# A change to a kernel

A Trainium2 kernel in Tile for eight cores. Each change is traced through the code before it is run; then its result is given, and at the end why.

## The inputs

From the reference program:

~~~python
kernel_name = 'mk_adj_ffn_d1_adj_r2_ceccd5'
~~~

The reference program's inputs, by name, type and shape, before any split over the cores:

~~~text
x: bfloat16 [16, 512, 128]
adj: bfloat16 [16, 512, 512]
L0_gnn_weight: bfloat16 [128, 128]
L0_gnn_bias: bfloat16 [128]
L0_ffn_Wr: bfloat16 [128, 8]
L0_ffn_br: bfloat16 [8]
L0_ffn_ln_g: bfloat16 [8, 128]
L0_ffn_ln_b: bfloat16 [8, 128]
L0_ffn_W1: bfloat16 [8, 128, 512]
L0_ffn_b1: bfloat16 [8, 512]
L0_ffn_W2: bfloat16 [8, 512, 128]
L0_ffn_b2: bfloat16 [8, 128]
~~~

## The kernel

This version passes the check below.

~~~python
import contextlib
import ml_dtypes
import numpy as np
import concourse.bass as bass
import concourse.tile as tile
from concourse import mybir
from concourse.replica_groups import get_cc_xor_peer_info
BF = mybir.dt.bfloat16
F32 = mybir.dt.float32
ALU = mybir.AluOpType
ACTF = mybir.ActivationFunctionType
ENG = mybir.EngineType
EPS = 1e-5
E, D, H, NT, NB = 8, 128, 512, 4, 2
def input_shard_spec():
    ax = ("core_a", "core_b", "hbm")
    return {"x": (ax, None, None), "adj": (ax, None, None)}
def kernel(tc, ins, outs):
    nc = tc.nc
    ins = {k: v[tuple(slice(None) for _ in v.shape)] for k, v in ins.items()}
    x, adj, out = ins["x"], ins["adj"], outs[0][:, :, :]
    c_np = np.zeros((128, 256), dtype=np.float32)
    c_np[:, :128] = np.eye(128)
    c_np[:, 128:] = np.eye(128)
    c_np[127, 128:] = -1.0
    c_np[:, 255] = 0.0
    c_d = nc.inline_tensor(c_np.astype(ml_dtypes.bfloat16), name="const_c")
    with contextlib.ExitStack() as st:
        cp = st.enter_context(tc.sbuf_pool(name="cp", bufs=1))
        wk = st.enter_context(tc.sbuf_pool(name="wk", bufs=2))
        hp = st.enter_context(tc.sbuf_pool(name="hp", bufs=4))
        psX = st.enter_context(tc.psum_pool(name="psX", bufs=1))
        psZ = st.enter_context(tc.psum_pool(name="psZ", bufs=1))
        psH = st.enter_context(tc.psum_pool(name="psH", bufs=2))
        psY = st.enter_context(tc.psum_pool(name="psY", bufs=2))
        def T(name, shape, dt=BF):
            return cp.tile(shape, dt, name=name)
        xA = [T(f"xA{b}", [128, NT, D]) for b in range(NB)]
        adjT = [T(f"adjT{b}", [128, NT, 512]) for b in range(NB)]
        xT = [T(f"xT{b}", [128, 1, 512]) for b in range(NB)]
        W, Wr, WT = T("W", [128, D]), T("Wr", [128, E]), T("WT", [128, D])
        cst_c = T("cst_c", [128, 256])
        ident, Mc = cst_c[:, 0:128], cst_c[:, 128:256]
        pack, packT = T("pack", [128, 128]), T("packT", [128, 33])
        selr = T("selr", [128, 128])
        brb = T("brb", [128, E])
        W1, W2 = T("W1", [128, E, H]), T("W2", [128, E, NT, D])
        b1z, b2 = T("b1z", [128, E, H]), T("b2", [E, D])
        L, W1f = T("L", [128, E, 128]), T("W1f", [128, E, NT, D])
        wwh, wwl, cst = T("wwh", [128, E]), T("wwl", [128, E]), T("cst", [128, 16], F32)
        ones = T("ones", [128, 512])
        epst = T("epst", [128, 2], F32)
        xn0 = [T(f"xn0_{b}", [128, NT, D]) for b in range(NB)]
        xn = [T(f"xn{b}", [128, NT, D]) for b in range(NB)]
        zT = [T(f"zT{b}", [128, NT, 128]) for b in range(NB)]
        xnT = [T(f"xnT{b}", [128, 512]) for b in range(NB)]
        G = [T(f"G{b}", [128, NT, E], F32) for b in range(NB)]
        Gb = [T(f"Gb{b}", [128, NT, E]) for b in range(NB)]
        GT = [T(f"GT{b}", [E, 512]) for b in range(NB)]
        acc = [T(f"acc{b}", [128, NT, D], F32) for b in range(NB)]
        pieces = [(0, 0, 4), (1, 0, 2), (1, 2, 2)]
        fin = [T(f"fin{i}", [128, n, D]) for i, (b, t0, n) in enumerate(pieces)]
        recv = [T(f"recv{i}", [128, 7, n, D]) for i, (b, t0, n) in enumerate(pieces)]
        mv1 = [T(f"mv1_{b}", [128, NT, 2], F32) for b in range(NB)]
        mv2 = [T(f"mv2_{b}", [128, NT, 2], F32) for b in range(NB)]
        r1 = [T(f"r1_{b}", [128, NT], F32) for b in range(NB)]
        ru = [T(f"ru_{b}", [128, NT, 2], F32) for b in range(NB)]
        V, P, A, PE = nc.vector, nc.gpsimd, nc.scalar, nc.tensor
        man = tc.manual_schedule(engines={ENG.PE, ENG.Activation, ENG.DVE, ENG.Pool, ENG.SP})
        man.__enter__()
        w1v = ins["L0_ffn_W1"].rearrange("e d h -> d e h")
        w2v = ins["L0_ffn_W2"].rearrange("e (c p) d -> p e c d", c=NT)
        P.memset(pack[:], 0.0)
        nc.sync.dma_start(out=xA[0][:], in_=x[0].rearrange("(t p) d -> p t d", p=128))
        nc.sync.dma_start_transpose(out=adjT[0][:], in_=adj[0])
        nc.sync.dma_start_transpose(out=xT[0][:], in_=x[0])
        nc.scalar.dma_start(out=W[:], in_=ins["L0_gnn_weight"][:, :])
        nc.scalar.dma_start(out=Wr[:], in_=ins["L0_ffn_Wr"][:, :])
        nc.scalar.dma_start(out=cst_c[:], in_=c_d[:])
        nc.scalar.dma_start(out=W1[:, 0:2], in_=w1v[:, 0:2])
        P.dma_start(out=pack[32:33], in_=ins["L0_gnn_bias"][None, :])
        P.dma_start(out=pack[0:8], in_=ins["L0_ffn_ln_g"][:, :])
        P.dma_start(out=pack[8:16], in_=ins["L0_ffn_ln_b"][:, :])
        P.memset(b1z[96:128].bitcast(F32), 0.0)
        nc.sync.dma_start(out=b1z[127:128], in_=ins["L0_ffn_b1"][None, :, :])
        nc.sync.dma_start(out=W1[:, 2:4], in_=w1v[:, 2:4])
        nc.sync.dma_start(out=W2[:, 0:2], in_=w2v[:, 0:2])
        nc.sync.dma_start(out=xA[1][:], in_=x[1].rearrange("(t p) d -> p t d", p=128))
        nc.sync.dma_start_transpose(out=adjT[1][:], in_=adj[1])
        nc.sync.dma_start(out=W1[:, 4:6], in_=w1v[:, 4:6])
        nc.sync.dma_start_transpose(out=xT[1][:], in_=x[1])
        nc.sync.dma_start(out=W2[:, 2:4], in_=w2v[:, 2:4])
        nc.sync.dma_start(out=W1[:, 6:8], in_=w1v[:, 6:8])
        nc.sync.dma_start(out=W2[:, 4:8], in_=w2v[:, 4:8])
        P.dma_start(out=brb[:], in_=ins["L0_ffn_br"][None, :].broadcast_to([128, E]))
        P.dma_start(out=b2[:], in_=ins["L0_ffn_b2"][:, :])
        mhalf = T("mhalf", [128, NT, 2], F32)
        V.memset(ones[:], 1.0)
        V.memset(mhalf[:], -0.5)
        V.memset(epst[:, 0:1], EPS)
        V.memset(epst[:, 1:2], EPS * EPS)
        V.memset(selr[:], 0.0)
        V.memset(selr[32:33], 1.0)
        for b in range(NB):
            V.memset(xn[b][:, :, 127:128], 1.0)
        warm = T("warm", [128, 2], F32)
        A.activation(warm[:], epst[:], ACTF.Abs_reciprocal_sqrt)
        def junk(n, cols=512):
            jp = psY.tile([128, 512], F32, name="jp", tag="py")
            for _ in range(n):
                PE.matmul(jp[:, 0:cols], lhsT=ones[:, 0:128], rhs=ones[:, 0:cols], start=True, stop=True)
        def bn(mv, src, ts):
            s6 = wk.tile([128, NT, 6], F32, name="s6")
            for t in ts:
                V.bn_stats(s6[:, t], src(t))
            for t in ts:
                V.bn_aggr(mv[:, t], s6[:, t])
        def ln1_apply(b, eng, ts=range(NT)):
            for t in ts:
                eng.tensor_scalar(xn0[b][:, t], xA[b][:, t], mv1[b][:, t, 0:1], r1[b][:, t : t + 1],
                                  op0=ALU.subtract, op1=ALU.mult)
        def adj_cols(b, m, t0, nt):
            return adjT[b][:, m, :].rearrange("p (q t) -> p t q", t=NT)[:, t0 : t0 + nt]
        def x_cols(b):
            return xT[b][:, 0, :].rearrange("p (q t) -> p t q", t=NT)
        def gnn_mm(b, gps, t0, nt):
            xTv = x_cols(b)
            PE.matmul(gps, lhsT=selr[:], rhs=pack[:].unsqueeze(1).broadcast_to([128, nt, D]), start=True, stop=False,
                      skip_group_check=True)
            for t in range(nt):
                PE.matmul(gps[:, t], lhsT=xTv[:, t0 + t], rhs=ident, start=False, stop=False, skip_group_check=True)
            for t in range(nt):
                PE.matmul(gps[:, t], lhsT=zT[b][:, t0 + t], rhs=W[:], start=False, stop=True, skip_group_check=True)
        def lg_mm(b, lg):
            xTv = x_cols(b)
            for t in range(NT):
                PE.matmul(lg[:, t], lhsT=zT[b][:, t], rhs=wwh[:], start=True, stop=False)
                PE.matmul(lg[:, t], lhsT=zT[b][:, t], rhs=wwl[:], start=False, stop=False)
                PE.matmul(lg[:, t], lhsT=xTv[:, t], rhs=Wr[:], start=False, stop=True)
        def ln2_apply(b, src, ts):
            for t in ts:
                V.tensor_scalar(xn[b][:, t, 0:127], src(t)[:, 0:127], mv2[b][:, t, 0:1], ru[b][:, t, 1:2],
                                op0=ALU.subtract, op1=ALU.mult)
        def xn_tr(b, tp, ts):
            for k, t in enumerate(ts):
                PE.transpose(tp[:, k * 128 : (k + 1) * 128], xn[b][:, t, :], ident)
        def routing(b, lg):
            sh = [128, NT, E]
            rl, t1, rl2, rl3, rl4 = (wk.tile(sh, F32, name=f"rl{k}") for k in range(5))
            V.tensor_tensor(rl[:], lg[:], cst[:, 8:16].unsqueeze(1).broadcast_to(sh), op=ALU.add)
            V.tensor_tensor(t1[:], cst[:, 0:8].unsqueeze(1).broadcast_to(sh), mv2[b][:, :, 0:1].broadcast_to(sh), op=ALU.mult)
            yield
            V.tensor_tensor(rl2[:], rl[:], t1[:], op=ALU.subtract)
            yield
            V.tensor_tensor(rl3[:], rl2[:], ru[b][:, :, 0:1].broadcast_to(sh), op=ALU.mult)
            yield
            V.tensor_tensor(rl4[:], rl3[:], brb[:].unsqueeze(1).broadcast_to(sh), op=ALU.add)
            yield
            m8 = wk.tile([128, NT, 8], F32, name="m8")
            for t in range(NT):
                V.max(m8[:, t], rl4[:, t])
            yield
            d12, th = wk.tile([128, NT, 1], F32, name="d12"), wk.tile([128, NT, 1], F32, name="th")
            V.tensor_tensor(d12[:], m8[:, :, 0:1], m8[:, :, 1:2], op=ALU.subtract)
            e1, e2, ep, em, g0 = (wk.tile(sh, F32, name=f"e{k}") for k in range(5))
            for k, ek in ((0, e1), (1, e2)):
                V.tensor_tensor(ek[:], rl4[:], m8[:, :, k : k + 1].broadcast_to(sh), op=ALU.is_equal)
            yield
            A.activation(th[:], d12[:], ACTF.Tanh, scale=0.5)
            V.tensor_tensor(ep[:], e1[:], e2[:], op=ALU.add)
            V.tensor_tensor(em[:], e1[:], e2[:], op=ALU.subtract)
            yield
            V.tensor_tensor(g0[:], em[:], th[:].broadcast_to(sh), op=ALU.mult)
            yield
            g1 = wk.tile(sh, F32, name="g1")
            V.tensor_tensor(g1[:], g0[:], ep[:], op=ALU.add)
            yield
            V.tensor_scalar(G[b][:], g1[:], 0.5, None, op0=ALU.mult)
            V.tensor_scalar(Gb[b][:], g1[:], 0.5, None, op0=ALU.mult)
        def gate_T(b):
            gtp = psZ.tile([E, 512], BF, name="gtp", tag="pz")
            for t in range(NT):
                PE.transpose(gtp[:, t * 128 : (t + 1) * 128], Gb[b][:, t, :], ident)
            V.tensor_copy(GT[b][:], gtp[:])
        def b2_acc(b):
            b2p = psZ.tile([128, NT, D], F32, name="b2p", tag="pz")
            for t in range(NT):
                PE.matmul(b2p[:, t], lhsT=GT[b][:, t * 128 : (t + 1) * 128], rhs=b2[:], start=True, stop=True)
            V.tensor_tensor(acc[b][:], b2p[:], acc[b][:], op=ALU.add)
        def fold_mm(e, pool=None, tag="py"):
            ps = (pool or psY).tile([128, H], F32, name="fps", tag=tag)
            PE.matmul(ps[:], lhsT=L[:, e, :], rhs=W1[:, e, :], start=True, stop=True)
            return ps
        def fold_ev(e, eng, ps):
            wf = W1f[:, e].rearrange("p c q -> p (c q)")
            (A.copy if eng is A else V.tensor_copy)(wf, ps[:])
            P.tensor_tensor(wf[96:128], wf[96:128], b1z[96:128, e], op=ALU.add)
        def mk_L(e, k):
            P.tensor_tensor(L[:, e : e + k], Mc.unsqueeze(1).broadcast_to([128, k, 128]),
                            packT[:, e : e + k].unsqueeze(2).broadcast_to([128, k, 128]), op=ALU.mult)
            P.tensor_copy(L[:, e : e + k, 127], packT[:, 8 + e : 8 + e + k])
        hs = {}
        def Hs(b, e, g):
            hps = psH.tile([128, NT, 256], F32, name="hps", tag="ph")
            for c in range(NT):
                PE.matmul(hps[:, c], lhsT=W1f[:, e, c], rhs=xnT[b][:, g * 256 : (g + 1) * 256], start=True, stop=True)
            h = hp.tile([128, NT, 256], BF, name="h")
            A.activation(h[:], hps[:], ACTF.Gelu)
            hs[b, e, g] = h
        def Ys(b, e, g):
            h = hs.pop((b, e, g))
            yp = psY.tile([128, 2, D], F32, name="yp", tag="py")
            for t in range(2):
                for c in range(NT):
                    PE.matmul(yp[:, t], lhsT=h[:, c, t * 128 : (t + 1) * 128], rhs=W2[:, e, c],
                              start=(c == 0), stop=(c == NT - 1))
            return yp
        def comb(b, e, g, yp):
            for t in range(2):
                tt = 2 * g + t
                if e == E - 1:
                    dst = fin[0][:, tt] if b == 0 else fin[1 + g][:, t]
                else:
                    dst = acc[b][:, tt]
                V.scalar_tensor_tensor(dst, yp[:, t], G[b][:, tt, e : e + 1], acc[b][:, tt], op0=ALU.mult, op1=ALU.add)
        steps = [(0, e, g) for e in range(E) for g in range(2)]
        steps += [(1, e, g) for g in range(2) for e in range(E)]
        bn(mv1[0], lambda t: xA[0][:, t], range(NT))
        A.activation(r1[0][:], mv1[0][:, :, 1], ACTF.Abs_reciprocal_sqrt, bias=epst[:, 0:1])
        ln1_apply(0, V)
        junk(9)
        wtp = psX.tile([128, 128], BF, name="wtp", tag="px")
        pkT = psZ.tile([128, 128], BF, name="pkT", tag="pz")
        PE.transpose(pkT[:], pack[:], ident)
        A.copy(packT[:], pkT[:, 0:33])
        PE.transpose(wtp[:], W[:], ident)
        A.copy(WT[:], wtp[:])
        mk_L(0, 1)
        mk_L(1, 1)
        mk_L(2, 2)
        zps = []
        for g in range(2):
            zp = psH.tile([128, NT, 256], F32, name=f"zp{g}", tag="ph")
            zps.append(zp)
            for m in range(NT):
                PE.matmul(zp[:, 0], lhsT=xn0[0][:, m], rhs=adj_cols(0, m, 2 * g, 2), start=(m == 0), stop=(m == NT - 1))
        V.tensor_copy(zT[0][:, 0:2], zps[0][:, 0].rearrange("p (t q) -> p t q", q=128))
        A.copy(zT[0][:, 2:4], zps[1][:, 0].rearrange("p (t q) -> p t q", q=128))
        gp0 = psX.tile([128, NT, D], F32, name="gp", tag="px")
        gp1 = psZ.tile([128, NT, D], F32, name="gp1", tag="pz")
        lg0 = gp1[:, 2, 0 : NT * E].rearrange("p (t e) -> p t e", e=E)
        wwp = psY.tile([128, 32], F32, name="wwp", tag="py")
        PE.matmul(wwp[:, 0:8], lhsT=WT[:], rhs=Wr[:], start=True, stop=True)
        PE.matmul(wwp[:, 8:16], lhsT=ones[:, 0:128], rhs=Wr[:], start=True, stop=True)
        PE.matmul(wwp[:, 16:24], lhsT=packT[:, 32:33].broadcast_to([128, 128]), rhs=Wr[:], start=True, stop=True)
        V.tensor_copy(wwh[:], wwp[:, 0:8])
        V.tensor_copy(cst[:], wwp[:, 8:24])
        V.tensor_tensor(wwl[:], wwp[:, 0:8], wwh[:], op=ALU.subtract)
        gnn_mm(0, gp0[:, 0:2], 0, 2)
        f0 = fold_mm(0)
        gnn_mm(0, gp1[:, 0:2], 2, 2)
        lg_mm(0, lg0)
        f1 = fold_mm(1)
        fold_ev(0, A, f0)
        gsrc = lambda t: (gp0[:, t] if t < 2 else gp1[:, t - 2])
        def u_of(ts):
            A.activation(ru[0][:, ts[0] : ts[1] + 1, 1], mv2[0][:, ts[0] : ts[1] + 1, 1], ACTF.Abs_reciprocal_sqrt,
                         bias=epst[:, 1:2], scale=1.0 + EPS)
        bn(mv2[0], gsrc, (0, 1))
        u_of((0, 1))
        fold_ev(1, A, f1)
        f2 = fold_mm(2)
        bn(mv2[0], gsrc, (2, 3))
        u_of((2, 3))
        A.activation(ru[0][:, :, 0], mv2[0][:, :, 1], ACTF.Abs_reciprocal_sqrt, bias=epst[:, 0:1])
        mk_L(4, 2)
        mk_L(6, 2)
        A.activation(warm[:], epst[:], ACTF.Gelu)
        fold_ev(2, A, f2)
        rt = routing(0, lg0)
        tp = psH.tile([128, 2, 1024], BF, name="tp", tag="ph")
        junk(2)
        ln2_apply(0, gsrc, (0, 1, 2))
        xn_tr(0, tp[:, 0], (0, 1))
        junk(1)
        V.tensor_copy(xnT[0][:, 0:256], tp[:, 0, 0:256])
        ln2_apply(0, gsrc, (3,))
        next(rt)
        Hs(*steps[0])
        xn_tr(0, tp[:, 1], (2, 3))
        next(rt)
        V.tensor_copy(acc[0][:, 0:2], gp0[:, 0:2])
        V.tensor_copy(xnT[0][:, 256:512], tp[:, 1, 0:256])
        f3 = fold_mm(3)
        A.copy(acc[0][:, 2:4], gp1[:, 0:2])
        fold_ev(3, A, f3)
        s6b = wk.tile([128, NT, 6], F32, name="s6b")
        for t in range(3):
            next(rt)
            V.bn_stats(s6b[:, t], xA[1][:, t])
        next(rt)
        next(rt)
        V.bn_stats(s6b[:, 3], xA[1][:, 3])
        next(rt)
        Hs(*steps[1])
        V.bn_aggr(mv1[1][:, 0], s6b[:, 0])
        V.bn_aggr(mv1[1][:, 1], s6b[:, 1])
        next(rt)
        V.bn_aggr(mv1[1][:, 2], s6b[:, 2])
        V.bn_aggr(mv1[1][:, 3], s6b[:, 3])
        for _ in rt:
            pass
        s1 = {}
        def weave(i):
            fm = {1: (4, psX, "px"), 2: (5, psZ, "pz"), 5: (6, psY, "py"), 9: (7, psZ, "pz")}.get(i)
            if fm:
                s1["f", fm[0]] = fold_mm(*fm)
            if i == 0:
                ve = wk.tile([128, NT], F32, name="ve")
                P.tensor_scalar(ve[:], mv1[1][:, :, 1], EPS, None, op0=ALU.add)
                P.tensor_tensor(r1[1][:], ve[:], mhalf[:, :, 0], op=ALU.pow)
                ln1_apply(1, P, (0, 1))
            if i == 1:
                ln1_apply(1, P, (2, 3))
            if i == 2:
                fold_ev(4, V, s1["f", 4])
            if i == 3:
                fold_ev(5, A, s1["f", 5])
            if i == 5:
                fold_ev(6, V, s1["f", 6])
            if i in (4, 5):
                if i == 4:
                    s1["zp"] = psZ.tile([128, NT, 128], F32, name="zp1", tag="pz")
                for m in ((0, 1) if i == 4 else (2, 3)):
                    PE.matmul(s1["zp"][:], lhsT=xn0[1][:, m], rhs=adj_cols(1, m, 0, NT), start=(m == 0), stop=(m == NT - 1))
                if i == 5:
                    A.copy(zT[1][:], s1["zp"][:])
            if i == 6:
                s1["gp"] = psX.tile([128, NT, D], F32, name="gp", tag="px")
                gnn_mm(1, s1["gp"][:], 0, NT)
                s1["lg"] = psZ.tile([128, NT, E], F32, name="lg", tag="pz")
                lg_mm(1, s1["lg"])
                bn(mv2[1], lambda t: s1["gp"][:, t], range(NT))
                vv = wk.tile([128, NT, 2], F32, name="vv")
                P.tensor_scalar(vv[:, :, 1], mv2[1][:, :, 1], 1.0 + EPS, EPS * EPS, op0=ALU.mult, op1=ALU.add)
                P.tensor_tensor(ru[1][:, :, 1], vv[:, :, 1], mhalf[:, :, 1], op=ALU.pow)
                P.tensor_scalar(vv[:, :, 0], mv2[1][:, :, 1], EPS, None, op0=ALU.add)
                P.tensor_tensor(ru[1][:, :, 0], vv[:, :, 0], mhalf[:, :, 0], op=ALU.pow)
            if i == 7:
                s1["rt"] = routing(1, s1["lg"][:])
                next(s1["rt"])
            if i in (8, 9, 14, 15):
                t = {8: 0, 9: 1, 14: 2, 15: 3}[i]
                ln2_apply(1, lambda t: s1["gp"][:, t], (t,))
            if i == 9:
                fold_ev(7, V, s1["f", 7])
            if i in (10, 16):
                g = i // 16
                tp = psZ.tile([128, 256], BF, name=f"tp1{g}", tag="pz")
                xn_tr(1, tp, (2 * g, 2 * g + 1))
                V.tensor_copy(xnT[1][:, g * 256 : (g + 1) * 256], tp[:])
            if i == 9:
                for k in range(3):
                    P.memset(recv[k][:].bitcast(F32), 0.0)
            if 8 <= i <= 14:
                next(s1["rt"], None)
            if i == 15:
                for _ in s1["rt"]:
                    pass
            if i == 11:
                gate_T(0)
            if i == 12:
                b2_acc(0)
            if i == 13:
                A.copy(acc[1][:], s1["gp"][:])
            if i == 18:
                gate_T(1)
            if i == 19:
                b2_acc(1)
        n = len(steps)
        for i in range(n):
            if i + 2 < n:
                Hs(*steps[i + 2])
            yp = Ys(*steps[i])
            comb(*steps[i], yp)
            weave(i)
        man.__exit__(None, None, None)
        ov = out.rearrange("(r b) (p t) d -> b p r t d", b=NB, t=NT)
        with tc.collective(replica_groups=[list(range(8))], shared_outs=[r[:] for r in recv], sems=3) as cc:
            for i, (b, t0, nt) in enumerate(pieces):
                for arm in tc.SwitchCoreId([ENG.Pool], n=512):
                    rank = arm.logical % 8
                    if rank != 0:
                        peer = get_cc_xor_peer_info(arm.logical, rank, node_id_4=arm.node_id_4)
                        cc.remote_dma(recv[i][:, rank - 1], fin[i][:], remote_sem=cc.sems[i], pid=peer.peer_pid,
                                      routing_id=peer.peer_routing_id, dma_engine_mask=peer.peer_dma_mask)
                    else:
                        tot = 0
                        cc.wait_entry_barrier(synchronizes=[recv[i][:]])
                        for r in range(1, 8):
                            pr = get_cc_xor_peer_info(arm.logical, r, node_id_4=arm.node_id_4)
                            tot += bin(pr.peer_dma_mask).count("1")
                        cc.wait_inc(cc.sems[i], tot, acquire=[recv[i][:]])
                nc.sync.dma_start(out=ov[b][:, 0, t0 : t0 + nt, :], in_=fin[i][:])
                nc.sync.dma_start(out=ov[b][:, 1:8, t0 : t0 + nt, :].rearrange("p r t d -> p r (t d)"),
                                  in_=recv[i][:].rearrange("p r t d -> p r (t d)"))
~~~

## The check

Each version is built for the chip and then run in the instruction-level simulator with its race detector on. The run must end, and the outputs must be finite and agree with the reference within bounds. A version can fail by a data race, a semaphore race, a deadlock, NaN or inf, wrong values, a read of memory that it has not written, or a refusal by the build. The simulator fills memory that was never written with NaN and refuses most reads of bytes that still belong to an earlier tile. Tile gives a tile its slot at its first write; tiles of one tag take their slots in the order in which the code first writes them, while other ready work may be reordered; a deadlock over slots is found when the kernel is built.

## Change 1, to the kernel above

~~~diff
--- before.py
+++ after.py
@@ -36,6 +36,8 @@
         def T(name, shape, dt=BF):
             return cp.tile(shape, dt, name=name)
         xA = [T(f"xA{b}", [128, NT, D]) for b in range(NB)]
+        xB1, xb1, biasb = T("xB1", [128, NT, D]), T("xb1", [128, NT, D], F32), T("biasb", [128, D])
+        b1s, selb = T("b1s", [E, H]), T("selb", [E, E, 128])
         adjT = [T(f"adjT{b}", [128, NT, 512]) for b in range(NB)]
         xT = [T(f"xT{b}", [128, 1, 512]) for b in range(NB)]
         W, Wr, WT = T("W", [128, D]), T("Wr", [128, E]), T("WT", [128, D])
@@ -45,7 +47,7 @@
         selr = T("selr", [128, 128])
         brb = T("brb", [128, E])
         W1, W2 = T("W1", [128, E, H]), T("W2", [128, E, NT, D])
-        b1z, b2 = T("b1z", [128, E, H]), T("b2", [E, D])
+        b1z, B32 = T("b1z", [128, E, H]), T("B32", [NT * E, NT, D])
         L, W1f = T("L", [128, E, 128]), T("W1f", [128, E, NT, D])
         wwh, wwl, cst = T("wwh", [128, E]), T("wwl", [128, E]), T("cst", [128, 16], F32)
         ones = T("ones", [128, 512])
@@ -56,7 +58,7 @@
         xnT = [T(f"xnT{b}", [128, 512]) for b in range(NB)]
         G = [T(f"G{b}", [128, NT, E], F32) for b in range(NB)]
         Gb = [T(f"Gb{b}", [128, NT, E]) for b in range(NB)]
-        GT = [T(f"GT{b}", [E, 512]) for b in range(NB)]
+        GT = [T(f"GT{b}", [NT * E, 128]) for b in range(NB)]
         acc = [T(f"acc{b}", [128, NT, D], F32) for b in range(NB)]
         pieces = [(0, 0, 4), (1, 0, 2), (1, 2, 2)]
         fin = [T(f"fin{i}", [128, n, D]) for i, (b, t0, n) in enumerate(pieces)]
@@ -70,19 +72,26 @@
         man.__enter__()
         w1v = ins["L0_ffn_W1"].rearrange("e d h -> d e h")
         w2v = ins["L0_ffn_W2"].rearrange("e (c p) d -> p e c d", c=NT)
+        mhalf = T("mhalf", [128, NT, 2], F32)
+        warm = T("warm", [128, 2], F32)
+        x0v = x[0].rearrange("(t p) d -> p t d", p=128)
         P.memset(pack[:], 0.0)
-        nc.sync.dma_start(out=xA[0][:], in_=x[0].rearrange("(t p) d -> p t d", p=128))
-        nc.sync.dma_start_transpose(out=adjT[0][:], in_=adj[0])
-        nc.sync.dma_start_transpose(out=xT[0][:], in_=x[0])
-        nc.scalar.dma_start(out=W[:], in_=ins["L0_gnn_weight"][:, :])
-        nc.scalar.dma_start(out=Wr[:], in_=ins["L0_ffn_Wr"][:, :])
-        nc.scalar.dma_start(out=cst_c[:], in_=c_d[:])
-        nc.scalar.dma_start(out=W1[:, 0:2], in_=w1v[:, 0:2])
-        P.dma_start(out=pack[32:33], in_=ins["L0_gnn_bias"][None, :])
+        V.memset(epst[:, 0:1], EPS)
+        V.memset(epst[:, 1:2], EPS * EPS)
+        nc.scalar.dma_start(out=xA[0][:, 0:2], in_=x0v[:, 0:2])
+        nc.scalar.dma_start(out=xA[0][:, 2:4], in_=x0v[:, 2:4])
+        nc.sync.dma_start_transpose(out=adjT[0][:, :, 0:256], in_=adj[0][0:256])
+        A.activation(warm[:], epst[:], ACTF.Abs_reciprocal_sqrt)
+        nc.sync.dma_start(out=cst_c[:], in_=c_d[:])
+        nc.sync.dma_start_transpose(out=adjT[0][:, :, 256:512], in_=adj[0][256:512])
         P.dma_start(out=pack[0:8], in_=ins["L0_ffn_ln_g"][:, :])
         P.dma_start(out=pack[8:16], in_=ins["L0_ffn_ln_b"][:, :])
-        P.memset(b1z[96:128].bitcast(F32), 0.0)
-        nc.sync.dma_start(out=b1z[127:128], in_=ins["L0_ffn_b1"][None, :, :])
+        P.dma_start(out=pack[32:33], in_=ins["L0_gnn_bias"][None, :])
+        P.dma_start(out=W[:], in_=ins["L0_gnn_weight"][:, :])
+        P.dma_start(out=Wr[:], in_=ins["L0_ffn_Wr"][:, :])
+        P.dma_start(out=b1s[:], in_=ins["L0_ffn_b1"][:, :])
+        nc.scalar.dma_start(out=W1[:, 0:2], in_=w1v[:, 0:2])
+        nc.sync.dma_start_transpose(out=xT[0][:], in_=x[0])
         nc.sync.dma_start(out=W1[:, 2:4], in_=w1v[:, 2:4])
         nc.sync.dma_start(out=W2[:, 0:2], in_=w2v[:, 0:2])
         nc.sync.dma_start(out=xA[1][:], in_=x[1].rearrange("(t p) d -> p t d", p=128))
@@ -90,21 +99,17 @@
         nc.sync.dma_start(out=W1[:, 4:6], in_=w1v[:, 4:6])
         nc.sync.dma_start_transpose(out=xT[1][:], in_=x[1])
         nc.sync.dma_start(out=W2[:, 2:4], in_=w2v[:, 2:4])
+        nc.sync.dma_start(out=xB1[:], in_=x[1].rearrange("(p t) d -> p t d", t=NT))
         nc.sync.dma_start(out=W1[:, 6:8], in_=w1v[:, 6:8])
         nc.sync.dma_start(out=W2[:, 4:8], in_=w2v[:, 4:8])
         P.dma_start(out=brb[:], in_=ins["L0_ffn_br"][None, :].broadcast_to([128, E]))
-        P.dma_start(out=b2[:], in_=ins["L0_ffn_b2"][:, :])
-        mhalf = T("mhalf", [128, NT, 2], F32)
         V.memset(ones[:], 1.0)
         V.memset(mhalf[:], -0.5)
-        V.memset(epst[:, 0:1], EPS)
-        V.memset(epst[:, 1:2], EPS * EPS)
         V.memset(selr[:], 0.0)
         V.memset(selr[32:33], 1.0)
+        V.memset(selb[:].bitcast(F32), 0.0)
         for b in range(NB):
             V.memset(xn[b][:, :, 127:128], 1.0)
-        warm = T("warm", [128, 2], F32)
-        A.activation(warm[:], epst[:], ACTF.Abs_reciprocal_sqrt)
         def junk(n, cols=512):
             jp = psY.tile([128, 512], F32, name="jp", tag="py")
             for _ in range(n):
@@ -120,17 +125,13 @@
                 eng.tensor_scalar(xn0[b][:, t], xA[b][:, t], mv1[b][:, t, 0:1], r1[b][:, t : t + 1],
                                   op0=ALU.subtract, op1=ALU.mult)
         def adj_cols(b, m, t0, nt):
+            if b == 0:
+                return adjT[0][:, m, t0 * 128 : (t0 + nt) * 128]
             return adjT[b][:, m, :].rearrange("p (q t) -> p t q", t=NT)[:, t0 : t0 + nt]
         def x_cols(b):
+            if b == 0:
+                return xT[0][:, 0, :].rearrange("p (t q) -> p t q", t=NT)
             return xT[b][:, 0, :].rearrange("p (q t) -> p t q", t=NT)
-        def gnn_mm(b, gps, t0, nt):
-            xTv = x_cols(b)
-            PE.matmul(gps, lhsT=selr[:], rhs=pack[:].unsqueeze(1).broadcast_to([128, nt, D]), start=True, stop=False,
-                      skip_group_check=True)
-            for t in range(nt):
-                PE.matmul(gps[:, t], lhsT=xTv[:, t0 + t], rhs=ident, start=False, stop=False, skip_group_check=True)
-            for t in range(nt):
-                PE.matmul(gps[:, t], lhsT=zT[b][:, t0 + t], rhs=W[:], start=False, stop=True, skip_group_check=True)
         def lg_mm(b, lg):
             xTv = x_cols(b)
             for t in range(NT):
@@ -162,7 +163,7 @@
             yield
             d12, th = wk.tile([128, NT, 1], F32, name="d12"), wk.tile([128, NT, 1], F32, name="th")
             V.tensor_tensor(d12[:], m8[:, :, 0:1], m8[:, :, 1:2], op=ALU.subtract)
-            e1, e2, ep, em, g0 = (wk.tile(sh, F32, name=f"e{k}") for k in range(5))
+            e1, e2, ep, em, eh, g0 = (wk.tile(sh, F32, name=f"e{k}") for k in range(6))
             for k, ek in ((0, e1), (1, e2)):
                 V.tensor_tensor(ek[:], rl4[:], m8[:, :, k : k + 1].broadcast_to(sh), op=ALU.is_equal)
             yield
@@ -170,31 +171,30 @@
             V.tensor_tensor(ep[:], e1[:], e2[:], op=ALU.add)
             V.tensor_tensor(em[:], e1[:], e2[:], op=ALU.subtract)
             yield
-            V.tensor_tensor(g0[:], em[:], th[:].broadcast_to(sh), op=ALU.mult)
-            yield
-            g1 = wk.tile(sh, F32, name="g1")
-            V.tensor_tensor(g1[:], g0[:], ep[:], op=ALU.add)
-            yield
-            V.tensor_scalar(G[b][:], g1[:], 0.5, None, op0=ALU.mult)
-            V.tensor_scalar(Gb[b][:], g1[:], 0.5, None, op0=ALU.mult)
+            V.tensor_scalar(eh[:], ep[:], 1.0, 0.5, op0=ALU.min, op1=ALU.mult)
+            V.scalar_tensor_tensor(g0[:], em[:], 0.5, th[:].broadcast_to(sh), op0=ALU.mult, op1=ALU.mult)
+            yield
+            V.tensor_tensor(G[b][:], g0[:], eh[:], op=ALU.add)
+            V.tensor_tensor(Gb[b][:], g0[:], eh[:], op=ALU.add)
         def gate_T(b):
-            gtp = psZ.tile([E, 512], BF, name="gtp", tag="pz")
-            for t in range(NT):
-                PE.transpose(gtp[:, t * 128 : (t + 1) * 128], Gb[b][:, t, :], ident)
+            gtp = psZ.tile([NT * E, 128], BF, name="gtp", tag="pz")
+            PE.transpose(gtp[:], Gb[b][:].rearrange("p t e -> p (t e)"), ident)
             V.tensor_copy(GT[b][:], gtp[:])
         def b2_acc(b):
             b2p = psZ.tile([128, NT, D], F32, name="b2p", tag="pz")
-            for t in range(NT):
-                PE.matmul(b2p[:, t], lhsT=GT[b][:, t * 128 : (t + 1) * 128], rhs=b2[:], start=True, stop=True)
+            PE.matmul(b2p[:], lhsT=GT[b][:], rhs=B32[:], start=True, stop=True)
             V.tensor_tensor(acc[b][:], b2p[:], acc[b][:], op=ALU.add)
         def fold_mm(e, pool=None, tag="py"):
             ps = (pool or psY).tile([128, H], F32, name="fps", tag=tag)
-            PE.matmul(ps[:], lhsT=L[:, e, :], rhs=W1[:, e, :], start=True, stop=True)
+            PE.matmul(ps[:], lhsT=L[:, e, :], rhs=W1[:, e, :], start=True, stop=(e >= 4))
+            if e < 4:
+                PE.matmul(ps[:], lhsT=selb[:, e, :], rhs=b1s[:], start=False, stop=True)
             return ps
         def fold_ev(e, eng, ps):
             wf = W1f[:, e].rearrange("p c q -> p (c q)")
             (A.copy if eng is A else V.tensor_copy)(wf, ps[:])
-            P.tensor_tensor(wf[96:128], wf[96:128], b1z[96:128, e], op=ALU.add)
+            if e >= 4:
+                P.tensor_tensor(wf[96:128], wf[96:128], b1z[96:128, e], op=ALU.add)
         def mk_L(e, k):
             P.tensor_tensor(L[:, e : e + k], Mc.unsqueeze(1).broadcast_to([128, k, 128]),
                             packT[:, e : e + k].unsqueeze(2).broadcast_to([128, k, 128]), op=ALU.mult)
@@ -222,157 +222,166 @@
                     dst = fin[0][:, tt] if b == 0 else fin[1 + g][:, t]
                 else:
                     dst = acc[b][:, tt]
-                V.scalar_tensor_tensor(dst, yp[:, t], G[b][:, tt, e : e + 1], acc[b][:, tt], op0=ALU.mult, op1=ALU.add)
-        steps = [(0, e, g) for e in range(E) for g in range(2)]
+                base = gsrc(tt) if (b == 0 and e == 0) else acc[b][:, tt]
+                V.scalar_tensor_tensor(dst, yp[:, t], G[b][:, tt, e : e + 1], base, op0=ALU.mult, op1=ALU.add)
+        steps = [(0, e, g) for e0 in (0,) for g in range(2) for e in (e0, e0 + 1)]
+        steps += [(0, e, g) for e in range(2, E) for g in range(2)]
         steps += [(1, e, g) for g in range(2) for e in range(E)]
-        bn(mv1[0], lambda t: xA[0][:, t], range(NT))
-        A.activation(r1[0][:], mv1[0][:, :, 1], ACTF.Abs_reciprocal_sqrt, bias=epst[:, 0:1])
+        for g in range(2):
+            bn(mv1[0], lambda t: xA[0][:, t], (2 * g, 2 * g + 1))
+            A.activation(r1[0][:, 2 * g : 2 * g + 2], mv1[0][:, 2 * g : 2 * g + 2, 1], ACTF.Abs_reciprocal_sqrt, bias=epst[:, 0:1])
         ln1_apply(0, V)
-        junk(9)
-        wtp = psX.tile([128, 128], BF, name="wtp", tag="px")
-        pkT = psZ.tile([128, 128], BF, name="pkT", tag="pz")
+        junk(7)
+        V.tensor_copy(selb[:, :, 127], ident[0:E, 0:E])
+        pkT = psX.tile([128, 128], BF, name="pkT", tag="px")
         PE.transpose(pkT[:], pack[:], ident)
         A.copy(packT[:], pkT[:, 0:33])
-        PE.transpose(wtp[:], W[:], ident)
-        A.copy(WT[:], wtp[:])
         mk_L(0, 1)
         mk_L(1, 1)
-        mk_L(2, 2)
-        zps = []
-        for g in range(2):
-            zp = psH.tile([128, NT, 256], F32, name=f"zp{g}", tag="ph")
-            zps.append(zp)
-            for m in range(NT):
-                PE.matmul(zp[:, 0], lhsT=xn0[0][:, m], rhs=adj_cols(0, m, 2 * g, 2), start=(m == 0), stop=(m == NT - 1))
-        V.tensor_copy(zT[0][:, 0:2], zps[0][:, 0].rearrange("p (t q) -> p t q", q=128))
+        zps = [psH.tile([128, NT, 256], F32, name=f"zp{g}", tag="ph") for g in range(2)]
+        for m in range(NT):
+            PE.matmul(zps[0][:, 0], lhsT=xn0[0][:, m], rhs=adj_cols(0, m, 0, 2), start=(m == 0), stop=(m == NT - 1))
+        wtp = psZ.tile([128, 128], BF, name="wtp", tag="pz")
+        PE.transpose(wtp[:], W[:], ident)
+        for m in range(NT):
+            PE.matmul(zps[1][:, 0], lhsT=xn0[0][:, m], rhs=adj_cols(0, m, 2, 2), start=(m == 0), stop=(m == NT - 1))
+        A.copy(zT[0][:, 0:2], zps[0][:, 0].rearrange("p (t q) -> p t q", q=128))
+        V.tensor_copy(WT[:], wtp[:])
         A.copy(zT[0][:, 2:4], zps[1][:, 0].rearrange("p (t q) -> p t q", q=128))
-        gp0 = psX.tile([128, NT, D], F32, name="gp", tag="px")
-        gp1 = psZ.tile([128, NT, D], F32, name="gp1", tag="pz")
-        lg0 = gp1[:, 2, 0 : NT * E].rearrange("p (t e) -> p t e", e=E)
+        gps = [psX.tile([128, NT, D], F32, name="gp", tag="px"), psZ.tile([128, NT, D], F32, name="gp1", tag="pz")]
+        def gnn0(g):
+            o = gps[g][:, 0:2]
+            PE.matmul(o, lhsT=selr[:], rhs=pack[:].unsqueeze(1).broadcast_to([128, 2, D]), start=True, stop=False,
+                      skip_group_check=True)
+            PE.matmul(o, lhsT=ident, rhs=xA[0][:, 2 * g : 2 * g + 2], start=False, stop=False, skip_group_check=True)
+            for t in range(2):
+                PE.matmul(gps[g][:, t], lhsT=zT[0][:, 2 * g + t], rhs=W[:], start=False, stop=True, skip_group_check=True)
+        gsrc = lambda t: gps[t // 2][:, t % 2]
         wwp = psY.tile([128, 32], F32, name="wwp", tag="py")
+        gnn0(0)
+        gnn0(1)
         PE.matmul(wwp[:, 0:8], lhsT=WT[:], rhs=Wr[:], start=True, stop=True)
         PE.matmul(wwp[:, 8:16], lhsT=ones[:, 0:128], rhs=Wr[:], start=True, stop=True)
         PE.matmul(wwp[:, 16:24], lhsT=packT[:, 32:33].broadcast_to([128, 128]), rhs=Wr[:], start=True, stop=True)
+        f0 = fold_mm(0)
+        def u_of(ts, k, c):
+            A.activation(ru[0][:, ts[0] : ts[1] + 1, k], mv2[0][:, ts[0] : ts[1] + 1, 1], ACTF.Abs_reciprocal_sqrt,
+                         bias=epst[:, k : k + 1], scale=c)
+        bn(mv2[0], gsrc, (0, 1))
+        u_of((0, 1), 1, 1.0 + EPS)
+        u_of((0, 1), 0, 1.0)
         V.tensor_copy(wwh[:], wwp[:, 0:8])
         V.tensor_copy(cst[:], wwp[:, 8:24])
+        bn(mv2[0], gsrc, (2, 3))
         V.tensor_tensor(wwl[:], wwp[:, 0:8], wwh[:], op=ALU.subtract)
-        gnn_mm(0, gp0[:, 0:2], 0, 2)
-        f0 = fold_mm(0)
-        gnn_mm(0, gp1[:, 0:2], 2, 2)
+        vv0 = wk.tile([128, 2, 2], F32, name="vv0")
+        P.tensor_scalar(vv0[:, :, 1], mv2[0][:, 2:4, 1], 1.0 + EPS, EPS * EPS, op0=ALU.mult, op1=ALU.add)
+        P.tensor_scalar(vv0[:, :, 0], mv2[0][:, 2:4, 1], EPS, None, op0=ALU.add)
+        P.tensor_tensor(ru[0][:, 2:4], vv0[:], mhalf[:, 0:2], op=ALU.pow)
+        fold_ev(0, A, f0)
+        A.activation(warm[:], epst[:], ACTF.Gelu)
+        lg0 = psY.tile([128, NT, E], F32, name="lg", tag="py")
         lg_mm(0, lg0)
-        f1 = fold_mm(1)
-        fold_ev(0, A, f0)
-        gsrc = lambda t: (gp0[:, t] if t < 2 else gp1[:, t - 2])
-        def u_of(ts):
-            A.activation(ru[0][:, ts[0] : ts[1] + 1, 1], mv2[0][:, ts[0] : ts[1] + 1, 1], ACTF.Abs_reciprocal_sqrt,
-                         bias=epst[:, 1:2], scale=1.0 + EPS)
-        bn(mv2[0], gsrc, (0, 1))
-        u_of((0, 1))
-        fold_ev(1, A, f1)
+        f1 = fold_mm(1, psH, "ph")
+        mk_L(2, 2)
+        ln2_apply(0, gsrc, (0, 1))
+        tp0 = psH.tile([128, 256], BF, name="tp0", tag="ph")
+        junk(2)
+        xn_tr(0, tp0, (0, 1))
+        V.tensor_copy(xnT[0][:, 0:256], tp0[:])
+        rt = routing(0, lg0)
+        fold_ev(1, V, f1)
+        Hs(*steps[0])
         f2 = fold_mm(2)
-        bn(mv2[0], gsrc, (2, 3))
-        u_of((2, 3))
-        A.activation(ru[0][:, :, 0], mv2[0][:, :, 1], ACTF.Abs_reciprocal_sqrt, bias=epst[:, 0:1])
+        Hs(*steps[1])
+        next(rt)
+        ln2_apply(0, gsrc, (2, 3))
+        tp1 = psY.tile([128, 256], BF, name="tp1", tag="py")
+        xn_tr(0, tp1, (2, 3))
+        next(rt)
+        V.tensor_copy(xnT[0][:, 256:512], tp1[:])
         mk_L(4, 2)
         mk_L(6, 2)
-        A.activation(warm[:], epst[:], ACTF.Gelu)
-        fold_ev(2, A, f2)
-        rt = routing(0, lg0)
-        tp = psH.tile([128, 2, 1024], BF, name="tp", tag="ph")
-        junk(2)
-        ln2_apply(0, gsrc, (0, 1, 2))
-        xn_tr(0, tp[:, 0], (0, 1))
-        junk(1)
-        V.tensor_copy(xnT[0][:, 0:256], tp[:, 0, 0:256])
-        ln2_apply(0, gsrc, (3,))
         next(rt)
-        Hs(*steps[0])
-        xn_tr(0, tp[:, 1], (2, 3))
-        next(rt)
-        V.tensor_copy(acc[0][:, 0:2], gp0[:, 0:2])
-        V.tensor_copy(xnT[0][:, 256:512], tp[:, 1, 0:256])
+        fold_ev(2, V, f2)
         f3 = fold_mm(3)
-        A.copy(acc[0][:, 2:4], gp1[:, 0:2])
-        fold_ev(3, A, f3)
-        s6b = wk.tile([128, NT, 6], F32, name="s6b")
-        for t in range(3):
-            next(rt)
-            V.bn_stats(s6b[:, t], xA[1][:, t])
-        next(rt)
-        next(rt)
-        V.bn_stats(s6b[:, 3], xA[1][:, 3])
-        next(rt)
-        Hs(*steps[1])
-        V.bn_aggr(mv1[1][:, 0], s6b[:, 0])
-        V.bn_aggr(mv1[1][:, 1], s6b[:, 1])
-        next(rt)
-        V.bn_aggr(mv1[1][:, 2], s6b[:, 2])
-        V.bn_aggr(mv1[1][:, 3], s6b[:, 3])
         for _ in rt:
             pass
+        fold_ev(3, V, f3)
+        P.memset(b1z[96:128, 4:8].bitcast(F32), 0.0)
+        nc.sync.dma_start(out=b1z[127:128, 4:8], in_=ins["L0_ffn_b1"][None, 4:8, :])
+        P.memset(B32[:].bitcast(F32), 0.0)
+        for t in range(NT):
+            nc.sync.dma_start(out=B32[8 * t : 8 * t + 8, t], in_=ins["L0_ffn_b2"][:, :])
+        P.dma_start(out=biasb[:], in_=ins["L0_gnn_bias"][None, :].broadcast_to([128, D]))
         s1 = {}
+        s6b = wk.tile([128, NT, 6], F32, name="s6b")
         def weave(i):
-            fm = {1: (4, psX, "px"), 2: (5, psZ, "pz"), 5: (6, psY, "py"), 9: (7, psZ, "pz")}.get(i)
+            fm = {1: (4, psX, "px"), 3: (5, psZ, "pz"), 6: (6, psY, "py"), 10: (7, psZ, "pz")}.get(i)
             if fm:
                 s1["f", fm[0]] = fold_mm(*fm)
-            if i == 0:
+            if i in (0, 1):
+                for t in (2 * i, 2 * i + 1):
+                    V.bn_stats(s6b[:, t], xA[1][:, t])
+                for t in (2 * i, 2 * i + 1):
+                    V.bn_aggr(mv1[1][:, t], s6b[:, t])
+            if i == 1:
                 ve = wk.tile([128, NT], F32, name="ve")
                 P.tensor_scalar(ve[:], mv1[1][:, :, 1], EPS, None, op0=ALU.add)
                 P.tensor_tensor(r1[1][:], ve[:], mhalf[:, :, 0], op=ALU.pow)
-                ln1_apply(1, P, (0, 1))
-            if i == 1:
-                ln1_apply(1, P, (2, 3))
+                ln1_apply(1, P)
             if i == 2:
                 fold_ev(4, V, s1["f", 4])
-            if i == 3:
+            if i == 4:
                 fold_ev(5, A, s1["f", 5])
-            if i == 5:
+            if i == 6:
                 fold_ev(6, V, s1["f", 6])
-            if i in (4, 5):
-                if i == 4:
+                P.tensor_tensor(xb1[:], xB1[:], biasb[:].unsqueeze(1).broadcast_to([128, NT, D]), op=ALU.add)
+            if i in (5, 6):
+                if i == 5:
                     s1["zp"] = psZ.tile([128, NT, 128], F32, name="zp1", tag="pz")
-                for m in ((0, 1) if i == 4 else (2, 3)):
+                for m in ((0, 1) if i == 5 else (2, 3)):
                     PE.matmul(s1["zp"][:], lhsT=xn0[1][:, m], rhs=adj_cols(1, m, 0, NT), start=(m == 0), stop=(m == NT - 1))
-                if i == 5:
+                if i == 6:
                     A.copy(zT[1][:], s1["zp"][:])
-            if i == 6:
-                s1["gp"] = psX.tile([128, NT, D], F32, name="gp", tag="px")
-                gnn_mm(1, s1["gp"][:], 0, NT)
-                s1["lg"] = psZ.tile([128, NT, E], F32, name="lg", tag="pz")
+            if i == 7:
+                gp = psX.tile([128, NT, D], F32, name="gp", tag="px")
+                for t in range(NT):
+                    PE.matmul(gp[:, t], lhsT=zT[1][:, t], rhs=W[:], start=True, stop=True)
+                s1["lg"] = psZ.tile([128, NT, E], F32, name="lg1", tag="pz")
                 lg_mm(1, s1["lg"])
-                bn(mv2[1], lambda t: s1["gp"][:, t], range(NT))
+                V.tensor_tensor(acc[1][:], gp[:], xb1[:], op=ALU.add)
+                bn(mv2[1], lambda t: acc[1][:, t], range(NT))
                 vv = wk.tile([128, NT, 2], F32, name="vv")
                 P.tensor_scalar(vv[:, :, 1], mv2[1][:, :, 1], 1.0 + EPS, EPS * EPS, op0=ALU.mult, op1=ALU.add)
                 P.tensor_tensor(ru[1][:, :, 1], vv[:, :, 1], mhalf[:, :, 1], op=ALU.pow)
                 P.tensor_scalar(vv[:, :, 0], mv2[1][:, :, 1], EPS, None, op0=ALU.add)
                 P.tensor_tensor(ru[1][:, :, 0], vv[:, :, 0], mhalf[:, :, 0], op=ALU.pow)
-            if i == 7:
+            if i == 8:
                 s1["rt"] = routing(1, s1["lg"][:])
                 next(s1["rt"])
-            if i in (8, 9, 14, 15):
-                t = {8: 0, 9: 1, 14: 2, 15: 3}[i]
-                ln2_apply(1, lambda t: s1["gp"][:, t], (t,))
-            if i == 9:
+            if i in (9, 10, 14, 15):
+                t = {9: 0, 10: 1, 14: 2, 15: 3}[i]
+                ln2_apply(1, lambda t: acc[1][:, t], (t,))
+            if i == 10:
                 fold_ev(7, V, s1["f", 7])
-            if i in (10, 16):
+            if i in (11, 16):
                 g = i // 16
                 tp = psZ.tile([128, 256], BF, name=f"tp1{g}", tag="pz")
                 xn_tr(1, tp, (2 * g, 2 * g + 1))
                 V.tensor_copy(xnT[1][:, g * 256 : (g + 1) * 256], tp[:])
-            if i == 9:
+            if i == 10:
                 for k in range(3):
                     P.memset(recv[k][:].bitcast(F32), 0.0)
-            if 8 <= i <= 14:
+            if 9 <= i <= 14:
                 next(s1["rt"], None)
             if i == 15:
                 for _ in s1["rt"]:
                     pass
-            if i == 11:
+            if i == 12:
                 gate_T(0)
-            if i == 12:
+            if i == 13:
                 b2_acc(0)
-            if i == 13:
-                A.copy(acc[1][:], s1["gp"][:])
             if i == 18:
                 gate_T(1)
             if i == 19:
@@ -385,7 +394,7 @@
             comb(*steps[i], yp)
             weave(i)
         man.__exit__(None, None, None)
-        ov = out.rearrange("(r b) (p t) d -> b p r t d", b=NB, t=NT)
+        ov = [out.rearrange("(r b) (t p) d -> b p r t d", b=NB, t=NT)[0], out.rearrange("(r b) (p t) d -> b p r t d", b=NB, t=NT)[1]]
         with tc.collective(replica_groups=[list(range(8))], shared_outs=[r[:] for r in recv], sems=3) as cc:
             for i, (b, t0, nt) in enumerate(pieces):
                 for arm in tc.SwitchCoreId([ENG.Pool], n=512):
~~~

### Trace

1. Hunks in order:
 - New tiles: `xB1`, `xb1`, `biasb`, `b1s`, `selb`. `b2` becomes `B32` [32,4,128]; `GT` becomes [32,128].
 - Loads: `xA[0]` in halves on scalar, `adjT[0]` as two half transposes, `W`, `Wr`, `b1s` on Pool, `xB1` added. The `epst` memsets and `warm` move up; `selb` is zeroed.
 - `adj_cols`, `x_cols`: image 0 uses (t p) token order. `gnn_mm` is removed.
 - `routing`: six `e{k}` tiles, with the half and the min folded in.
 - `gate_T`, `b2_acc`: one transpose, one matmul. `fold_mm`, `fold_ev`: the bias goes through `selb` for e < 4.
 - `comb`: `base` is `gsrc(tt)` for b = 0, e = 0. `steps` starts (0,0,0),(0,1,0),(0,0,1),(0,1,1).
 - Prologue rewritten over tags px, pz, py, ph; late loads of `b1z`, `B32`, `biasb`.
 - `weave`: indices shift by about one; image 1 goes through `acc[1]` and `xb1`.
 - `ov` becomes a list, with image 0 viewed "(t p)".

2. Are the new loads consistent with their readers? `adj[0][0:256]` is [256,512]; transposed it is [512,256], filling `adjT[0][:, :, 0:256]` as [128,4,256]. The second half fills columns 256:512. `adj_cols(0, m, 0, 2)` reads columns 0:256, `(0, m, 2, 2)` reads 256:512. All crossbar transposes stay on sync, so there is one transposing stream. The Trainium skill warns about two streams, and that condition does not arise.

3. Does the token order of image 0 agree throughout? `xA[0]` is "(t p)", so tile t holds tokens 128t to 128t+127. zT block t holds the same tokens, and `x_cols(0)` "(t q)" gives the same block. `PE.matmul(o, lhsT=ident, rhs=xA[0][:, 2 * g : 2 * g + 2]...)` adds x in that order. Image 1 keeps "(p t)": `xB1` is loaded "(p t)" and `adj_cols(1)` splits "(q t)". The orders match.

4. Does the bias path give row 127? `selb` is zeroed on all 8 partitions, then `selb[:, :, 127]` takes `ident[0:E, 0:E]`. With lhsT `selb[:, e, :]` [8,128] and `b1s` [8,512], output row 127 is b1[e] and the others get 0. For e = 4 to 7, `b1z[96:128, 4:8]` is zeroed and row 127 loaded, and `fold_ev` reads exactly e in 4..7. No unwritten byte is read.

5. `b2_acc`: `Gb` [128,(t e)=32] transposes to [32,128]. `B32[8t:8t+8, t]` holds b2 and the rest is zero. The product at (q, t, d) sums only the eight rows of t. 512 fp32 columns fit one bank. Correct.

6. Do the slots jam? PSUM: psX 1 bank, psZ 1, psH 2×2, psY 2, total 8. Tag py order: jp, wwp, f0, lg0, jp, f2, tp1, f3, yp. lg0 takes the slot freed by jp or wwp after `wwl`. The second jp needs f0 evicted by `fold_ev(0, A, f0)`, which waits only on earlier work. f2 follows jp. tp1 needs lg0's read in the first `next(rt)`, which precedes `ln2_apply(0, gsrc, (2, 3))` on Vector. f3 needs f2's eviction, issued before. The first yp takes tp1's slot, freed by the `xnT` copy. Tag ph: zp0, zp1, f1, tp0, then the hidden tiles; each release is earlier in program order. No cycle appears.

7. Px and pz with the longer-lived `gps`: gps[0] is last read by `comb` of step 0, gps[1] by `comb` of step 2, that is (0,0,1). `fold_mm(4, psX)` is in weave(1), `fold_mm(5, psZ)` in weave(3). Both come after. Step 1 is (0,1,0) and reads `acc[0][:, 0:2]` written by step 0; step 3 reads 2:4 written by step 2. Order holds.

8. What are the operands of the new `comb`? `V.scalar_tensor_tensor(dst, yp[:, t], G[...], base, ...)` with base = `gsrc(tt)` = `gps[t // 2][:, t % 2]`. `yp` is a psY tile and gps are psX and psZ tiles, so at steps 0 and 2 both tensor inputs are in PSUM. The parent had copied gp0 and gp1 into `acc[0]` first, and those copies are removed. The Trainium skill's PSUM page states that a VectorE instruction may take at most one tensor input from PSUM, and that the second is read as zeros on trn2. Taken literally, image 0 would lose its residual; a builder enforcing the rule would refuse. G is a [P,1] scalar in SBUF and does not count. This is a fault on every schedule.

9. Does image 1 share it? `V.tensor_tensor(acc[1][:], gp[:], xb1[:], op=ALU.add)` has one PSUM input; later bases are `acc`. Closed. `b2_acc` likewise has one.

10. Routing: G = 0.5·th·(e1−e2) + 0.5·min(e1+e2,1). With distinct top two, the first gets 0.5+0.5·th, the second 0.5−0.5·th, as before. On an exact tie th = 0, em = 0 and min gives 0.5. Closed.

11. The output view. For b = 0, `out.rearrange("(r b) (t p) d -> b p r t d", ...)[0]` has d step 1 count 128, t step 128·128 = 16384 count 4, p step 128. The untouched store then does `ov[b][:, 1:8, t0 : t0 + nt, :].rearrange("p r t d -> p r (t d)")`. Merging t and d into one [step, count] pair needs t's step to equal 128. In the parent's "(p t)" view t's step was 128, so the merge was legal. Now 16384 ≠ 128 for piece 0 with nt = 4, so no single pair describes the group. Pieces 1 and 2 use image 1 and still merge. The other grouping rearranges, `wf`, `Gb` and the `recv` side of the same store, are contiguous. This is met while the kernel is being built.

12. Space: additions are about 2 KiB for `xb1`, 1 KiB for `xB1`, 2 KiB for `selb`, 1 KiB each for `b1s` and `B32`; growth is small.

13. Weighing: two faults are independent of schedule. The two-PSUM-input `scalar_tensor_tensor` breaks an operand rule, and the (t d) merge cannot be expressed as an access pattern. The merge must stop the build unless the library keeps split dims, and the operand may stop it too. Should both slip through, zeros for the residual would give wrong values. The forecast is refusal at build, with wrong values as the alternative.

Verdict before the run: the build refuses it (chance of passing: 6 in 100).

### Result

The version was refused by the build.

~~~text
AssertionError: scalar_tensor_tensor: in0 and in1 cannot both be in PSUM; an instruction reads at most one non-scalar input from PSUM (copy one to SBUF first)
~~~

## Trying a fix

Step 8 found this: `in0` of the refused `scalar_tensor_tensor` is `yp[:, t]`, a psY tile, and `in1` is `base`, which for image 0 and expert 0 is `gsrc(tt)` in psX or psZ. Step 11's non-contiguous `(t d)` store group, likely hidden behind this message, is mended too.

~~~diff
--- before.py
+++ after.py
@@ -223,6 +223,7 @@
                 else:
                     dst = acc[b][:, tt]
-                base = gsrc(tt) if (b == 0 and e == 0) else acc[b][:, tt]
-                V.scalar_tensor_tensor(dst, yp[:, t], G[b][:, tt, e : e + 1], base, op0=ALU.mult, op1=ALU.add)
+                if b == 0 and e == 0:
+                    V.tensor_copy(acc[b][:, tt], gsrc(tt))
+                V.scalar_tensor_tensor(dst, yp[:, t], G[b][:, tt, e : e + 1], acc[b][:, tt], op0=ALU.mult, op1=ALU.add)
         steps = [(0, e, g) for e0 in (0,) for g in range(2) for e in (e0, e0 + 1)]
         steps += [(0, e, g) for e in range(2, E) for g in range(2)]
@@ -412,4 +413,7 @@
                         cc.wait_inc(cc.sems[i], tot, acquire=[recv[i][:]])
                 nc.sync.dma_start(out=ov[b][:, 0, t0 : t0 + nt, :], in_=fin[i][:])
-                nc.sync.dma_start(out=ov[b][:, 1:8, t0 : t0 + nt, :].rearrange("p r t d -> p r (t d)"),
-                                  in_=recv[i][:].rearrange("p r t d -> p r (t d)"))
+                if b == 0:
+                    nc.sync.dma_start(out=ov[b][:, 1:8, t0 : t0 + nt, :], in_=recv[i][:])
+                else:
+                    nc.sync.dma_start(out=ov[b][:, 1:8, t0 : t0 + nt, :].rearrange("p r t d -> p r (t d)"),
+                                      in_=recv[i][:].rearrange("p r t d -> p r (t d)"))
~~~

The copy leaves one PSUM input in each `scalar_tensor_tensor`, and the fp32 residual stays exact. The last reads of `gps` remain in steps 0 and 2, before `fold_mm(4)` and `fold_mm(5)`, so the slots still turn over. The image 0 store becomes a four-dimensional access like the `W2` load, and needs no merge. The remaining risk is a second hidden fault: the half transposes into `adjT[0]`, the broadcast `scalar_tensor_tensor` in `routing`, or the Pool `pow`. Chance of passing: 77 in 100.

The patched version was refused by the build.

~~~text
ValueError: Unable to balance aps with more than 3 dims for APs out and recv0_164 with shapes [128, 7, 4, 128] and [128, 28, 1, 128]; aps [[128, 128], [131072, 7], [16384, 4], [1, 128]] and [[3584, 128], [128, 28], [1, 1], [1, 128]]
Generated at kernel.py:416
ant_traceback:   File "test.py", line 543, in test_kernel
_ret = kernel(tc, ins, outs)
File "kernel.py", line 416, in kernel
nc.sync.dma_start(out=ov[b][:, 1:8, t0 : t0 + nt, :], in_=recv[i][:])
I-1680:  SP DMACopy wait:S[Pool_88]>=32 wait:S[Pool_sequencer_88]>=1 wait:S[DMAHW7_88]>=32 wait:S[DMAHOSTGEN0_88]>=16 wait:S[collective_0_88]>=80 out=[sym_ap(out)] in=[sym_ap(recv0_164)] queue=qSPDynamicHW mode=Copy oob_is_err=True cce_op=AluOpType.bypass single_packet=False ant_dge_precooked=False  update:S[DMAHW7_88]+=16 layer=timed_kernel
~~~

### A second try, on top of the first

The first fault is gone, since the build now reaches the image 0 store; that store's patch fell short. The message names `out` with `[[128, 128], [131072, 7], [16384, 4], [1, 128]]`: partition, rank, tile and column. Change 1's "(t p)" view sets the tile step to 128 · 128 = 16384, so tile and column do not merge, and rank and tile do not either, as 131072 is not 4 · 16384 = 65536. Four dimensions remain, and balancing accepts three. The `W2` load was a wrong analogy: its expert step is 4 · 16384, so expert and chunk merge. `recv0_164` is contiguous in each partition, hence its 28 runs of 128. A repair has to drop one dimension. One store per tile leaves partition, rank and column on both sides, with four stores where one per rank would need seven.

~~~diff
--- before.py
+++ after.py
@@ -414,5 +414,6 @@
                 nc.sync.dma_start(out=ov[b][:, 0, t0 : t0 + nt, :], in_=fin[i][:])
                 if b == 0:
-                    nc.sync.dma_start(out=ov[b][:, 1:8, t0 : t0 + nt, :], in_=recv[i][:])
+                    for t in range(nt):
+                        nc.sync.dma_start(out=ov[b][:, 1:8, t0 + t, :], in_=recv[i][:, :, t, :])
                 else:
                     nc.sync.dma_start(out=ov[b][:, 1:8, t0 : t0 + nt, :].rearrange("p r t d -> p r (t d)"),
~~~

Each store now has shape [128, 7, 128] on both sides: steps 128, 131072, 1 in DRAM and 3584, 512, 1 in SBUF, so three dimensions suffice. The four stores cover disjoint output rows and each reads `recv[0]`, so each waits for the acquired count. They add three DMAs. The build had traced everything before this line; races or wrong values found only later are the remaining risk. Chance of passing: 83 in 100.

The patched version passed the check.

The run confirms that both refusals are gone and that no slot deadlock, race or wrong value followed, in the simulator and not on a chip. The patch cures both. It takes back the removal of the copies out of PSUM, now four `V.tensor_copy` calls in `comb`, and splits one store into four. No other printed instruction has two PSUM inputs. The first forecast's "a four-dimensional access like the `W2` load" is false, as the second try says.

## Why change 1 failed

One rule decides the first refusal: a VectorE instruction reads at most one non-scalar input from PSUM. The message states it, and so does the Trainium skill's PSUM page. Before the change, the copies into `acc[0]` kept `comb` within it.

The second message gives the other rule: a DMA's access patterns must balance in three dimensions or fewer. The old "(p t)" view let tile and column merge.

On a chip. The build refuses this version, so no program exists and nothing reaches a chip.

The trace in hindsight. The verdict was right, and step 8 decided it.

Step 6 has two slips. The first is "lg0 takes the slot freed by jp or wwp". The slot of `jp` had already gone to `f0`, because `wwp` still awaited its reads when `f0` was written; `lg0` takes the slot of `wwp` or of `f0`. The second is "f3 needs f2's eviction": the `xnT` copy that frees the slot of `tp1` comes earlier on Vector than `fold_ev(2, V, f2)`, so `f3` takes the slot of `tp1`, and the first `yp` gets the slot of `f2`, not that of `tp1`. The absence of a jam is unaffected, and the last run bears it out.

Step 11's arithmetic for image 0 holds, but the merge itself was never run: `comb` is traced first, and the first try had already removed the merge. Step 13's way out, "unless the library keeps split dims", would not have saved the store, since the unmerged form was refused for its four dimensions. Step 13 also did not say that `comb` comes first.

To carry over. When a change drops a copy out of PSUM and lets a VectorE instruction read the accumulator directly, name the memory of each tensor input, first loop trip included: only one may be PSUM. When it changes the token order of an output view, count again the dimensions that each store keeps after merging.
